# A change to a kernel

A Trainium2 kernel in raw Bass. Each change is traced through the code before it is run; then its result is given, and at the end why.

## The inputs

The reference program's inputs, by name, type and shape:

~~~text
x: float32 [16, 64, 512]
ctx_4096: float32 [16, 64, 512]
pos_BxS2: int32 [16, 64]
mask_BxSxS2_ik0: int32 [16, 64, 64]
L0_attn_w_attn: float32 [512, 1536]
L0_attn_b_attn: float32 [1536]
L0_attn_w_proj: float32 [512, 512]
L0_attn_b_proj: float32 [512]
L0_xattn_Wq: float32 [512, 4096]
L0_xattn_Wk: float32 [512, 1024]
L0_xattn_Wv: float32 [512, 1024]
L0_xattn_Wo: float32 [4096, 512]
L0_ffn_base_W: float32 [512, 512]
L0_ffn_router_W: float32 [8, 512]
L0_ffn_lora_A: float32 [8, 512, 16]
L0_ffn_lora_B: float32 [8, 16, 512]
L1_attn_wq: float32 [4096, 512]
L1_attn_wk: float32 [1024, 512]
L1_attn_wv: float32 [1024, 512]
L1_attn_wo: float32 [512, 4096]
L1_xattn_Wq: float32 [512, 512]
L1_xattn_bq: float32 [512]
L1_xattn_Wk: float32 [512, 512]
L1_xattn_bk: float32 [512]
L1_ffn_gate_q: int32 [1376, 512]
L1_ffn_gate_scale: float32 [1376]
L1_ffn_gate_A: float32 [512, 32]
L1_ffn_gate_B: float32 [32, 1376]
L1_ffn_up_q: int32 [1376, 512]
L1_ffn_up_scale: float32 [1376]
L1_ffn_up_A: float32 [512, 32]
L1_ffn_up_B: float32 [32, 1376]
L1_ffn_down_q: int32 [512, 1376]
L1_ffn_down_scale: float32 [512]
L1_ffn_down_A: float32 [1376, 32]
L1_ffn_down_B: float32 [32, 512]
~~~

## The kernel

This version passes the check below. Parts that the changes do not touch are left out, as marked.

~~~python
import math
from contextlib import ExitStack
import concourse.bass as bass
import numpy as np
from concourse import mybir
F32 = mybir.dt.float32
F32R = mybir.dt.float32r
I32 = mybir.dt.int32
U32 = mybir.dt.uint32
ALU = mybir.AluOpType
ACT = mybir.ActivationFunctionType
AXX = mybir.AxisListType.X
P = 128
B, S, D = 16, 64, 512
TOK = B * S
NT = TOK // P
KC = D // P
HALF = TOK // 2
NH, HD = 32, 128
KVH = 8
GROUP = NH // KVH
NPAIR = KVH // 2
A_HD = D // NH
WINDOW = S + TOK + S
EXPERTS, RANK = 8, 16
INNER, LR_RANK = 1376, 32
NI = -(-INNER // P)
# ... lines 28 to 33 left out
def f32(ap):
    return ap.bitcast(F32)
def build_program(nc, io):
    ctx = ExitStack()
    def sb(stack, name, shape, dt=F32):
        return stack.enter_context(nc.sbuf_tensor("sb_" + name, shape, dt))
    def sem(name):
        return ctx.enter_context(nc.semaphore(name))
# ... lines 42 to 46 left out
    bankA = [ctx.enter_context(nc.psum_tensor(f"bankA{i}", [P, 512], F32)) for i in range(2)]
    bankT = [ctx.enter_context(nc.psum_tensor(f"bankT{i}", [P, 512], F32)) for i in range(2)]
    bankY = [ctx.enter_context(nc.psum_tensor(f"bankY{i}", [P, 512], F32)) for i in range(2)]
    bankO = ctx.enter_context(nc.psum_tensor("bankO", [P, 2, 512], F32))
# ... lines 51 to 59 left out
    def product(out, pairs, start=True, stop=True):
# ... lines 61 to 63 left out
    def three(lhs, rhs):
        return [(lhs[0], rhs[0]), (lhs[0], rhs[1]), (lhs[1], rhs[0])]
    def window(kt, b, *lead):
        at = S + b * S - (S if b % 2 == 0 else 0)
# ... lines 68 to 77 left out
    def ln_roots(act, n, g):
        first, end = LN_GROUPS[g]
        act.wait_ge(ln_mean, n * NT + end)
        nc.scalar.activation(rstd[:, first:end], moments[:, first:end, 1], ACT.Sqrt, bias=epsilon[:]).then_inc(ln_sqrt, 1)
# ... lines 82 to 110 left out
    def ln_low_parts(dve, n, tiles=range(NT)):
# ... lines 112 to 115 left out
    def ln_high_parts(act, n, tiles=range(NT)):
# ... lines 117 to 120 left out
    def ln_tensor(pe, n, tiles=range(4, NT)):
        for t in tiles:
# ... lines 123 to 125 left out
            for k in range(KC):
                done = nc.tensor.transpose(ln_banks[t][:, k * P:(k + 1) * P], xtok[:, t, k * P:(k + 1) * P], ident[:])
# ... lines 128 to 155 left out
    y_ready = sem("A_yready"); y_done = sem("A_ydone")
    with ExitStack() as mem:
# ... lines 158 to 161 left out
        V = sb(mem, "AV", [P, KC, B, P])
# ... lines 163 to 175 left out
        pt = [sb(mem, f"Apt{i}", [P, D]) for i in range(2)]
# ... lines 177 to 199 left out
        with nc.Block() as block:
# ... lines 201 to 232 left out
            def _(pool):
# ... lines 234 to 236 left out
                for n, x in enumerate(order):
# ... lines 238 to 250 left out
                    nc.gpsimd.tensor_tensor(dst[1], at, f32(dst[0]), ALU.subtract).then_inc(w_low, 1)
# ... lines 252 to 265 left out
            def _(pe):
                for k in range(KC):
                    pe.wait_ge(in_low, k + 1)
                    for i in range(4):
                        if k == 0 and i < 2:
                            pe.wait_ge(w_low, order.index(("qk", i)) + 1)
                        done = product(kqbank[i], three([w[:, i % 2, k, :] for w in wqk], [w[:, k, i // 2 * HALF:(i // 2 + 1) * HALF] for w in xT]), start=k == 0, stop=k == KC - 1)
                        if k == KC - 1:
                            done.then_inc(a_ready, 1)
                def values(t):
                    if t >= 2:
                        v_drained(pe, t - 2)
                    for k in range(KC):
                        if t == 0:
                            pe.wait_ge(w_low, order.index(("v", k)) + 1)
                        done = product(bankT[t % 2][:], three([w[:, k, t * P:(t + 1) * P] for w in xT], [w[:, k, :] for w in wbig]), start=k == 0, stop=k == KC - 1)
                    done.then_inc(a_ready, 1)
                def project(c, i, chunks):
# ... lines 284 to 292 left out
                    done = product(bankY[a][:], [x for k in chunks for x in three([w[:, a, k, :] for w in wqk], [w[:, k, cols] for w in xT])],
                                   start=0 in chunks, stop=KC - 1 in chunks)
                    if KC - 1 in chunks:
                        done.then_inc(a_ready, 1)
                def scores(n):
# ... lines 298 to 303 left out
                    for a in range(2):
                        done = nc.tensor.matmul(bankA[n % 2][:, a * 256:(a + 1) * 256], qz[h][:, pr, 2 * a:2 * a + 2, :].rearrange("p f s -> p (f s)"),
                                                kd[h][:, 2 * pr + a].rearrange("p j k -> p (j k)"), start=True, stop=True)
                    done.then_inc(s_ready, 1)
                def attend(n):
                    c, bp_ = n // NT, n % NT
                    if n == 0:
                        pe.wait_ge(v_zero, 2)
                        v_drained(pe, 3)
                        v_drained(pe, NT - 1)
                        pe.wait_ge(k_moved, 6)
                        pe.wait_ge(q_done, 6)
                    if n >= LAST_CHUNK + 2:
                        pe.wait_ge(o_low, n - 1 - LAST_CHUNK)
                    elif n >= 2:
                        pe.wait_ge(o_done, n - 1)
                    pe.wait_ge(pt_done, n + 1)
                    for a in range(2):
                        for e in range(2):
                            for jj in range(2):
                                b, m = 2 * bp_ + e, jj + (0 if a == e else 2)
                                at = (2 * a + jj) * P + e * S
                                done = nc.tensor.matmul(bankO[32 * m:32 * m + 32, n % 2, e * S:(e + 1) * S], V[:, c, b, 32 * m:32 * m + 32],
                                                        pt[n % 2][:, at:at + S], start=True, stop=True)
                    done.then_inc(o_ready, 1)
# ... lines 329 to 337 left out
                def output_last(t):
                    pe.wait_ge(o_low, t + 1)
                    product(bankY[t % 2][:], three([w[:, KC - 1, :] for w in oS[t % 2]], [w[:, KC - 1, :] for w in wbig]), start=False).then_inc(y_ready, 1)
# ... lines 341 to 345 left out
                for n in range(UNITS):
                    pe.wait_ge(st["prob"], n + 1)
                    if n >= 2:
                        pe.wait_ge(pt_done, n - 1)
                    else:
                        v_drained(pe, NT - 2 + n)
                    for i in range(4):
                        done = nc.tensor.transpose(bankT[n % 2][:, i * P:(i + 1) * P], sc[n % 3][:, 2 * i:2 * i + 2, :].rearrange("p j k -> p (j k)"), ident[:])
                    done.then_inc(t_ready, 1)
# ... lines 355 to 366 left out
            def _(act):
                for k in range(KC):
                    act.wait_ge(in_xT[k], 16)
                    nc.scalar.activation(xT[0][:, k, :], rawx[:, k, :], ACT.Copy).then_inc(in_high, 1)
                def values(t):
                    act.wait_ge(a_ready, 4 + t + 1)
                    for e in range(2):
                        for j, rows in enumerate((LOW, HIGH)):
                            nc.scalar.activation(V[rows, :, 2 * t + e, :].rearrange("p c (m j d) -> p c m j d", j=2, d=A_HD)[:, :, :, j, :],
                                                 bankT[t % 2][e * S:(e + 1) * S].rearrange("p (c m j d) -> p c m j d", c=KC, j=2, d=A_HD)[:, :, :, j, :],
                                                 ACT.Copy).then_inc(v_late, 1)
                def keys(c, h):
# ... lines 379 to 388 left out
                    for j in range(4):
                        nc.scalar.activation(kd[h][:, :, j, :], kt[:].rearrange("p r e s -> p (r e) s"), ACT.Copy, scale=own[:, j:j + 1]).then_inc(k_done, 1)
# ... lines 391 to 402 left out
                def move(n):
                    c, t = n // NT, n % NT
                    act.wait_ge(o_ready, n + 1)
                    src = bankO[:, n % 2, 0:P]
                    if n < LAST_CHUNK:
                        nc.scalar.activation(V[:, c - 1, t, :] if c else first_o[:, t, :], src, ACT.Identity, bias=bv[:, c:c + 1]).then_inc(o_done, 1)
                    else:
                        if t >= 2:
                            act.wait_ge(y_ready, t - 1)
                        nc.scalar.activation(oS[t % 2][0][:, c, :], src, ACT.Identity, bias=bv[:, c:c + 1]).then_inc(o_high, 1)
                def split_early(t):
                    if t >= 2:
                        act.wait_ge(y_ready, t - 1)
                    act.wait_ge(o_done, LAST_CHUNK - NT + t + 1)
                    nc.scalar.activation(oS[t % 2][0][:, 0, :], first_o[:, t, :], ACT.Copy).then_inc(e_high, 1)
                    nc.scalar.activation(oS[t % 2][0][:, 1:KC - 1, :], V[:, 0:KC - 2, t, :], ACT.Copy).then_inc(e_high, 1)
# ... lines 419 to 429 left out
                for n in range(UNITS):
                    act.wait_ge(t_ready, n + 1)
                    if n >= 2:
                        act.wait_ge(o_ready, n - 1)
                    nc.scalar.activation(pt[n % 2][:], bankT[n % 2][:], ACT.Copy).then_inc(pt_done, 1)
                    if n:
                        move(n - 1)
                    if n == UNITS - 2:
                        ln_roots(act, 0, 0)
# ... lines 439 to 448 left out
            def _(dve):
                nc.vector.memset(v_blocks(LOW, 1), 0.0).then_inc(v_zero, 1)
                for k in range(KC):
                    dve.wait_ge(in_high, k + 1)
                    nc.vector.tensor_tensor(xT[1][:, k, :], rawx[:, k, :], f32(xT[0][:, k, :]), ALU.subtract).then_inc(in_low, 1)
                def values(t):
                    dve.wait_ge(a_ready, 4 + t + 1)
                    for e in range(2):
                        for j, rows in enumerate((LOW, HIGH)):
                            nc.vector.tensor_copy(V[rows, :, 2 * t + e, :].rearrange("p c (m j d) -> p c m j d", j=2, d=A_HD)[:, :, :, j, :],
                                                  bankT[t % 2][e * S:(e + 1) * S].rearrange("p (c m j d) -> p c m j d", c=KC, j=2, d=A_HD)[:, :, :, j, :]).then_inc(v_early, 1)
                def front(n):
# ... lines 461 to 470 left out
                    nc.vector.tensor_tensor(s3, s3, mx[:, n % 2, :].unsqueeze(2).to_broadcast([P, HEADS, S]), ALU.subtract).then_inc(st["sub"], 1)
# ... lines 472 to 481 left out
                def low_early(t):
                    dve.wait_ge(e_high, 2 * (t + 1))
                    if t >= 2:
                        dve.wait_ge(y_ready, t - 1)
                    nc.vector.tensor_tensor(oS[t % 2][1][:, 0, :], first_o[:, t, :], f32(oS[t % 2][0][:, 0, :]), ALU.subtract).then_inc(e_low, 1)
                    nc.vector.tensor_tensor(oS[t % 2][1][:, 1:KC - 1, :], V[:, 0:KC - 2, t, :], f32(oS[t % 2][0][:, 1:KC - 1, :]), ALU.subtract).then_inc(e_low, 1)
                def low_last(t):
                    dve.wait_ge(o_high, t + 1)
                    nc.vector.scalar_tensor_tensor(oS[t % 2][1][:, KC - 1, :], bankO[:, t % 2, 0:P], bv[:, KC - 1:KC], f32(oS[t % 2][0][:, KC - 1, :]),
                                                   ALU.add, ALU.subtract).then_inc(o_low, 1)
                    dve.wait_ge(o_low, t + 1)
                def residual(t):
                    dve.wait_ge(y_ready, t + 1)
                    dve.wait_ge(pbias, t + 1)
                    nc.vector.tensor_tensor(xtok[:, t, :], xtok[:, t, :], bankY[t % 2][:], ALU.add).then_inc(y_done, 1)
                    dve.wait_ge(y_done, t + 1)
                    ln_follow(dve, 0, t)
# ... lines 499 to 507 left out
                for n in range(UNITS):
# ... lines 509 to 513 left out
                    if LAST_CHUNK < n < UNITS - 1:
                        residual(n - LAST_CHUNK - 1)
                low_last(NT - 1)
                residual(NT - 2)
                residual(NT - 1)
    SLOTS = 2 * NT
    KEYS_AT = SLOTS - 3
    VALUES_AT = {10: 4, 12: 5, 14: 6, 15: 7}
    def slot_banks(u, final):
        banks = []
        if u + 2 < SLOTS or not final:
            banks.append(("S", u + 2))
        if u in VALUES_AT and not final:
            banks.append(("V", VALUES_AT[u]))
        if u + 6 < SLOTS or not final:
            banks.append(("Q", u + 6))
        if u == KEYS_AT and not final:
            banks += [("K", n) for n in range(4, 8)]
        return banks
    def late(u):
        return u % 4 == 2
    START = [("V", n) for n in range(4)] + [("K", n) for n in range(4)] + [("Q", n) for n in range(4)] + [("Q", 4), ("S", 0), ("S", 1), ("Q", 5)]
    TURN = [x for u in range(SLOTS) for x in slot_banks(u, False)]
    LAST = [x for u in range(SLOTS) for x in slot_banks(u, True)]
# ... lines 538 to 543 left out
    class Part:
        def __init__(self, it, order, blocks):
            started = order is not START
            self.it, self.order, self.blocks, self.final = it, order, blocks, order is LAST
            self.banks, self.qks, self.weights = it * TURN_BANKS, it * TURN_QK, it * len(TURN_BLOCKS)
# ... lines 549 to 560 left out
        def unit(self, u):
            return self.it * SLOTS + u
    assert not any(len(x) % 2 for x in (START, TURN, LAST, START_BLOCKS, TURN_BLOCKS, LAST_BLOCKS))
    group_names = ("w_high", "w_low", "padded", "a_ready", "swapped", "roped", "turned", "qk_done", "v_done",
                   "t_ready", "pt_done", "o_ready", "o_high", "o_low", "wo_used", "y_ready", "y_done")
    group_sems = [raw_of["G"], softmax_stages("G")] + [sem("G_" + name) for name in group_names]
    tabled = sem("G_tabled"); flipped = sem("G_flipped"); bounded = sem("G_bounded"); in_bound = sem("G_inbound")
    def grouped_attention(tag, norm, first, source, rope, following):
        w_raw, st, w_high, w_low, padded, a_ready, swapped, roped, turned, qk_done, v_done, \
            t_ready, pt_done, o_ready, o_high, o_low, wo_used, y_ready, y_done = group_sems
        final = first + NPAIR - 1
        with ExitStack() as mem:
            with ExitStack() as early:
                sb(early, f"{tag}rows", [P, NT, 2 * P])
                mask = sb(early, f"{tag}mask", [P, NT, P], I32); hidden = sb(early, f"{tag}hidden", [P, NT, P])
            qT = sb(mem, f"{tag}qT", [P, B, GROUP, S])
            wk = [sb(mem, f"{tag}wk{i}", [P, 2, KC, HD], F32R) for i in range(2)]
            wv = [sb(mem, f"{tag}wv{i}", [P, KC, 2 * HD], F32R) for i in range(2)]
            wq = [sb(mem, f"{tag}wq{i}", [P, GROUP, KC, HD], F32R) for i in range(2)]
            wo = [sb(mem, f"{tag}wo{i}", [P, GROUP, D], F32R) for i in range(2)]
            kt = sb(mem, f"{tag}kt", [P, 2, WINDOW])
# ... lines 582 to 588 stand in the diff
                table = sb(mem, f"{tag}table", [P, 2, TOK]); bound = sb(mem, f"{tag}bound", [P, NT, P])
            else:
                bound = sb(mem, f"{tag}bound", [P, P])
            bound_of = lambda u: bound[:, u % NT, :] if rope else bound[:]
            def halves(pair, pattern):
                flat = [w[:].rearrange(pattern) for w in pair]
                return [[f[:, i * BLK:(i + 1) * BLK] for f in flat] for i in range(2)]
            dst = {"k": [w[:].rearrange("p h k n -> p (h k n)") for w in wk], "v": [w[:].rearrange("p k n -> p (k n)") for w in wv]}
# ... lines 597 to 602 stand in the diff
                    turn(Part(it, TURN, TURN_BLOCKS))
                turn(Part(final, LAST, LAST_BLOCKS))
            with nc.Block() as block:
                @block.sync
                def _(sp):
                    if rope:
                        sp.dma_start(mask[:], io["mask"]).then_inc(in_bound, 16)
                    else:
                        sp.dma_start(bound[:], io["causal"]).then_inc(in_bound, 16)
                    def load(part):
                        for n in range(len(part.blocks)):
                            at = part.weights + n
                            if part.order is START and n < NRAW:
# ... lines 616 to 622 left out
                def _(pool):
                    part = Part(first, START, START_BLOCKS)
                    for n, name in enumerate(START_BLOCKS):
# ... lines 626 to 628 left out
                        nc.gpsimd.tensor_tensor(dst[name][1], raw[n % 2][:], f32(dst[name][0]), ALU.subtract).then_inc(w_low, 1)
# ... lines 630 to 632 left out
                def _(pe):
                    if first == 0:
                        pe.sem_inc(wo_used, 1)
                    ln_tensor(pe, norm)
                    def flip(*tiles):
                        for t in tiles:
                            if t >= 2:
                                pe.wait_ge(tabled, t - 1)
                            for i in range(2):
                                done = nc.tensor.transpose(bankO[:, t % 2, i * P:(i + 1) * P], table_rows[:, t, i * P:(i + 1) * P], ident[:])
                            done.then_inc(flipped, 1)
                    def wait_drained(part, x):
                        kind, n = x
                        if kind == "S":
                            pe.wait_ge(st["masked"], part.unit(n) + 1)
                        elif kind == "V":
                            pe.wait_ge(v_done, part.it * 4 + n + 1)
                        else:
                            pe.wait_ge(roped if rope else qk_done, part.qk(x) + 1)
                    def take(part, x):
# ... lines 653 to 655 left out
                        elif part.order is not START:
                            wait_drained(part, ("Q", 5) if at else ("S", 1))
                            if at == 0:
                                wait_drained(part, ("V", 3))
                        return bankA[part.buffer(x)]
                    def project(part, x):
                        bank, (kind, n) = take(part, x), x
                        if part.order is START and not (rope and kind in "KV"):
                            tiles = {"V": max(2 * n + 2, 4), "K": NT // 2 * (n % 2 + 1), "Q": NT // 2 * (n // 4 + 1), "S": NT // 2}[kind]
                            pe.wait_ge(ln_low, norm * NT + tiles)
                        if kind == "K":
# ... lines 667 to 670 left out
                            cols = slice(n % 2 * HALF, (n % 2 + 1) * HALF)
                            done = product(bank[:], [x for k in range(KC) for x in three([w[:, n // 2 % 2, k, :] for w in wk], [s[:, k, cols] for s in source])])
                        elif kind == "Q":
                            if n % 8 in (0, 2):
                                pe.wait_ge(w_low, part.block({0: "q0", 2: "q1", 8: "q0", 10: "q1", 16: "q2", 18: "q3"}[n]))
                            cols = slice(n // 4 % 2 * HALF, (n // 4 % 2 + 1) * HALF)
                            done = product(bank[:], [x for k in range(KC) for x in three([w[:, n % 4, k, :] for w in wq], [s[:, k, cols] for s in xT])])
                        elif kind == "V":
                            if n % 4 == 0:
                                pe.wait_ge(w_low, part.block("v"))
                            for t in (n % 4 * 2, n % 4 * 2 + 1):
                                done = product(bank[:, t % 2 * 256:t % 2 * 256 + 256],
                                               [x for k in range(KC) for x in three([s[:, k, t * P:(t + 1) * P] for s in source], [w[:, k, :] for w in wv])])
                        else:
                            t, j = n % NT, n // NT % 2
                            if n % 4 == 0:
                                needed = ("K", 7) if n == SLOTS else ("Q", n // NT * 8 + (3 if t == 0 else 7))
                                pe.wait_ge(qk_done, part.qk(needed) + 1)
                            for hp in range(2):
                                for b in range(2):
                                    at = (hp * 2 + b) * P
                                    done = nc.tensor.matmul(bank[:, at:at + P], qT[:, 2 * t + b, 2 * hp:2 * hp + 2, :].rearrange("p h q -> p (h q)"),
                                                            window(kt, 2 * t + b, slice(None), j), start=True, stop=True)
                        done.then_inc(a_ready, 1)
                    def output(part, u):
                        if u % NT == 0:
# ... lines 697 to 708 stand in the diff
                        for x in START:
                            if rope and x == ("V", 0):
                                pe.wait_ge(ln_low, norm * NT + 4)
                            if rope and x[0] == "V":
                                flip(2 * x[1], 2 * x[1] + 1)
                            project(part, x)
                    def turn(part):
                        for u in range(SLOTS):
                            banks = slot_banks(u, part.final)
                            pe.wait_ge(st["prob"], part.unit(u) + 1)
                            pe.wait_ge(pt_done, part.unit(u) + 1)
                            for hp in range(2):
                                done = nc.tensor.transpose(bankT[u % 2][:, hp * P:(hp + 1) * P], sc[u % 4][:, hp].rearrange("p b k -> p (b k)"), ident[:])
# ... lines 722 to 743 stand in the diff
                def projected(u, final):
                    return [("Q", u + 5)] * (u % NT > 0 and (u + 5 < SLOTS or not final)) + [("K", n) for n in range(4, 8) if u == KEYS_AT + 1 and not final]
                def projected_last(u, final):
                    return [("Q", u + 6)] * (u % NT == NT - 1 and (u + 6 < SLOTS or not final))
                def half_of(x):
                    kind, n = x
                    h = n % 2 if kind == "K" else n // 4 % 2
                    if kind == "K":
                        return kt[:, n // 2 % 2, S + h * HALF:S + h * HALF + HALF].rearrange("p (b s) -> p b s", s=S), h
                    return qT[:, h * B // 2:(h + 1) * B // 2, n % 4, :], h
                @block.scalar
                def _(act):
                    ln_high_parts(act, norm)
                    if first == 0:
                        act.sem_inc(pt_done, 2)
                    def queries_or_keys(part, x):
                        act.wait_ge(a_ready, part.bank(x) + 1)
                        if rope:
                            if part.order is not START or only_qk(START).index(x) >= 2:
                                act.wait_ge(qk_done, part.qk(x) - 1)
                            for i in range(2):
                                nc.scalar.activation(sw[part.swap(x)][64 * i:64 * i + 64, :], bankA[part.buffer(x)][64 - 64 * i:P - 64 * i, :], ACT.Copy).then_inc(swapped, 1)
                        else:
                            nc.scalar.activation(half_of(x)[0], bankA[part.buffer(x)][:].rearrange("p (b s) -> p b s", s=S), ACT.Copy).then_inc(qk_done, 1)
                    def values(part, n):
                        act.wait_ge(a_ready, part.bank(("V", n)) + 1)
                        i = n % 4 * 2
                        nc.scalar.activation(V[:, i:i + 2, :].rearrange("p t n -> p (t n)"), bankA[part.buffer(("V", n))][:], ACT.Copy).then_inc(v_done, 1)
                    def exp(part, u):
                        act.wait_ge(st["sub"], part.unit(u) + 1)
                        flat = sc[u % 4][:].rearrange("p a b k -> p (a b k)")
                        nc.scalar.activation(flat, flat, ACT.Exp, scale=HD ** -0.5).then_inc(st["exp"], 1)
                    def weights_high(part, name):
# ... lines 777 to 779 left out
                        if name in ("o0", "o2"):
                            act.wait_ge(wo_used, part.it * 2 + (1 if name == "o0" else 2))
                        elif name in ("o1", "o3"):
                            act.wait_ge(y_done, part.it * SLOTS + (2 if name == "o1" else NT + 2))
# ... lines 784 to 787 left out
                        nc.scalar.activation(dst[name][0], raw[n % 2][:], ACT.Copy).then_inc(w_high, 1)
                    def start(part):
                        for x in START:
                            if x[0] == "V":
                                values(part, x[1])
                            elif x[0] == "S":
# ... lines 794 to 798 left out
                    def turn(part):
                        for u in range(SLOTS):
                            banks = projected(u, part.final)
                            if len(banks) > 1:
                                for x in banks:
                                    queries_or_keys(part, x)
                            if u % NT == 0:
                                weights_high(part, "o2" if u else "o0")
                            act.wait_ge(t_ready, part.unit(u) + 1)
                            nc.scalar.activation(pt[u % 2][:], bankT[u % 2][:, 0:GROUP * S], ACT.Copy).then_inc(pt_done, 1)
                            if u % NT == 0:
                                weights_high(part, "o3" if u else "o1")
                            if late(u - 1) and (u + 1 < SLOTS or not part.final):
# ... lines 812 to 830 stand in the diff
                @block.vector
                def _(dve):
                    ln_low_parts(dve, norm)
                    if first == 0:
                        dve.sem_inc(o_low, 1)
                        dve.sem_inc(y_done, 2)
                    dve.wait_ge(in_bound, 16 * (first // NPAIR + 1))
                    if rope:
                        def to_table(*tiles):
                            for t in tiles:
                                dve.wait_ge(flipped, t + 1)
                                nc.vector.tensor_copy(table[:, :, t * P:(t + 1) * P], bankO[:, t % 2, 0:2 * P].rearrange("p (a c) -> p a c", a=2)).then_inc(tabled, 1)
                        to_table(0, 1)
                        nc.vector.tensor_scalar(hidden[:], mask[:], 0, -1.0e9 * HD ** 0.5, ALU.is_equal, ALU.mult).then_inc(bounded, 1)
# ... lines 845 to 852 left out
                    def rotate(part, *banks):
                        for x in banks:
                            to, h = half_of(x)
                            half, b = slice(h * HALF, (h + 1) * HALF), sw[part.swap(x)]
# ... lines 857 to 865 left out
                    def front(part, u):
# ... lines 867 to 869 left out
                        nc.vector.tensor_tensor(s3, bankA[part.buffer(("S", u))][:].rearrange("p (a c) -> p a c", a=2)[:, :, S:S + P],
                                                bound_of(u).unsqueeze(1).to_broadcast([P, 2, P]), ALU.min).then_inc(st["masked"], 1)
                        yield
                        dve.wait_ge(st["masked"], part.unit(u) + 1)
                        nc.vector.tensor_reduce(mx[:, u % 2, :], s4, AXX, ALU.max).then_inc(st["max"], 1)
                        yield
                        dve.wait_ge(st["max"], part.unit(u) + 1)
                        nc.vector.tensor_tensor(s4, s4, mx[:, u % 2, :].unsqueeze(2).to_broadcast([P, 4, S]), ALU.subtract).then_inc(st["sub"], 1)
                    def back(part, u):
                        s4 = sc[u % 4][:].rearrange("p a b k -> p (a b) k")
                        dve.wait_ge(st["exp"], part.unit(u) + 1)
                        nc.vector.tensor_reduce(sm[:, u % 2, :], s4, AXX, ALU.add).then_inc(st["sum"], 1)
                        yield
                        dve.wait_ge(st["sum"], part.unit(u) + 1)
                        nc.vector.reciprocal(ri[:, u % 2, :], sm[:, u % 2, :]).then_inc(st["inv"], 1)
                        yield
                        dve.wait_ge(st["inv"], part.unit(u) + 1)
                        nc.vector.tensor_tensor(s4, s4, ri[:, u % 2, :].unsqueeze(2).to_broadcast([P, 4, S]), ALU.mult).then_inc(st["prob"], 1)
                    def residual(part, u):
                        t = u % NT
                        dve.wait_ge(y_ready, part.unit(u) + 1)
                        nc.vector.tensor_tensor(xtok[:, t, :], xtok[:, t, :], bankY[u % 2][:], ALU.add).then_inc(y_done, 1)
                        if part.final and u >= NT:
                            dve.wait_ge(y_done, part.unit(u) + 3)
                            ln_follow(dve, norm + 1, t)
                    def weights_low(part, name):
# ... lines 896 to 899 left out
                        nc.vector.tensor_tensor(dst[name][1], raw[n % 2][:], f32(dst[name][0]), ALU.subtract).then_inc(w_low, 1)
                    def start(part):
                        if rope:
                            in_turns(rotate(part, *only_qk(START)[:8]))
                        in_turns(rotate(part, ("Q", 4)) if rope else None, front(part, 0))
                        in_turns(front(part, 1), back(part, 0))
                        if rope:
                            in_turns(rotate(part, ("Q", 5)))
                    def turn(part):
                        for u in range(SLOTS):
                            banks = projected(u, part.final)
                            scores = front(part, u + 2) if u + 2 < SLOTS or not part.final else None
                            if u % NT == 0:
                                weights_low(part, "o2" if u else "o0")
# ... lines 914 to 924 stand in the diff
                                weights_low(part, SPLIT_AT[u])
# ... lines 926 to 931 stand in the diff
                                residual(part, u)
                    run(dve, start, turn)
    grouped_attention("B", 0, 0, cT, True, (raw_of["C"], [(raw[0][:], io["war"]), (raw[1][:], io["wb"][:, 0:BLK])]))
    def block_loader(sp, blocks, raw, w_raw, w_low):
        for n, (src, rows, cols, *_) in enumerate(blocks):
            if n >= NRAW:
                sp.wait_ge(w_low, n - NRAW + 1)
                sp.dma_start(raw[n % NRAW][0:rows, 0:cols], src).then_inc(w_raw[n % NRAW], 16)
    def split_block(pool, n, rows, cols, dst, raw, w_raw, w_high, w_low):
        src = raw[n % NRAW][0:rows, 0:cols]
        pool.wait_ge(w_raw[n % NRAW], 16 * (n // NRAW + 1))
        high_part(dst[0], src).then_inc(w_high, 1)
        pool.wait_ge(w_high, n + 1)
        nc.gpsimd.tensor_tensor(dst[1], src, f32(dst[0]), ALU.subtract).then_inc(w_low, 1)
    w_raw = raw_of["C"]; w_high = sem("C_whigh"); w_low = sem("C_wlow")
    small = sem("C_small"); a_ready = sem("C_aready"); a_done = sem("C_adone"); route = sem("C_route"); route_exp = sem("C_rexp")
    t_ready = sem("C_tready"); m_high = sem("C_mhigh"); m_low = sem("C_mlow"); y_ready = sem("C_yready"); y_done = sem("C_ydone")
    ER = EXPERTS * RANK
    with ExitStack() as mem:
# ... lines 951 to 954 left out
        earlier = sb(mem, "Cearlier", [P, EXPERTS, EXPERTS])
# ... lines 956 to 958 left out
        ybank = [bankY[0][:], bankY[1][:], bankO[:, 0, :], bankO[:, 1, :]]
# ... lines 960 to 963 left out
        with nc.Block() as block:
# ... lines 965 to 970 left out
            def _(pool):
                for n, (_, rows, cols, dst) in enumerate(blocks):
                    split_block(pool, n, rows, cols, dst, raw, w_raw, w_high, w_low)
            @block.tensor
            def _(pe):
                tok = lambda t: slice(t * P, (t + 1) * P)
                ln_tensor(pe, 1)
                pe.wait_ge(w_low, 1)
                for t in range(NT):
# ... lines 980 to 982 left out
                    product(bankA[t % 2][:, 0:256], [x for k in range(KC) for x in three([s[:, k, tok(t)] for s in xT], [w[:, k, :] for w in war])]).then_inc(a_ready, 1)
                def dense(t):
                    if t >= 4:
                        pe.wait_ge(y_done, t - 3)
                    product(ybank[t % 4], [x for k in range(KC) for x in three([s[:, k, tok(t)] for s in xT], [w[:, k, :] for w in wb])], stop=False)
                def experts(t):
                    product(ybank[t % 4], three([m[:, tok(t)] for m in mT], [w[:] for w in wup]), start=False).then_inc(y_ready, 1)
# ... lines 990 to 994 left out
                for t in range(NT):
                    done = nc.tensor.transpose(bankT[t // 4][:, t % 4 * P:(t % 4 + 1) * P], mid[:, t, :], ident[:])
                    if t % 4 == 3:
                        done.then_inc(t_ready, 1)
# ... lines 999 to 1010 left out
            def _(act):
                ln_high_parts(act, 1)
                for t in range(NT):
                    act.wait_ge(a_ready, t + 1)
                    nc.scalar.activation(mid[:, t, :], bankA[t % 2][:, 0:ER], ACT.Copy).then_inc(a_done, 1)
                    nc.scalar.activation(lg[:, t, :], bankA[t % 2][:, ER:ER + EXPERTS], ACT.Copy).then_inc(a_done, 1)
                act.wait_ge(route, 2)
                nc.scalar.activation(pr[:].rearrange("p t e -> p (t e)"), pr[:].rearrange("p t e -> p (t e)"), ACT.Exp).then_inc(route_exp, 1)
                for h in range(2):
                    act.wait_ge(t_ready, h + 1)
                    nc.scalar.activation(mT[0][:, h * HALF:(h + 1) * HALF], bankT[h][:], ACT.Copy).then_inc(m_high, 1)
                ln_roots(act, 2, 0)
                ln_rest(act, 2)
            def add(dve, t):
                dve.wait_ge(y_ready, t + 1)
# ... lines 1026 to 1029 left out
            def _(dve):
                ln_low_parts(dve, 1)
                wide = lambda v: v[:].unsqueeze(2).to_broadcast([P, NT, EXPERTS])
                pairs = [P, NT, EXPERTS, EXPERTS]
# ... lines 1034 to 1041 left out
                nc.vector.tensor_tensor(pr[:], lg[:], wide(top), ALU.subtract).then_inc(route, 1)
# ... lines 1043 to 1047 left out
                other, own = pr[:].unsqueeze(2).to_broadcast(pairs), pr[:].unsqueeze(3).to_broadcast(pairs)
# ... lines 1049 to 1060 left out
                for h in range(2):
                    dve.wait_ge(m_high, h + 1)
                    nc.vector.tensor_tensor(mT[1][:, h * HALF:(h + 1) * HALF], bankT[h][:], f32(mT[0][:, h * HALF:(h + 1) * HALF]), ALU.subtract).then_inc(m_low, 1)
# ... lines 1064 to 1068 left out
    t_ready = sem("E_tready"); p_high = sem("E_phigh"); p_low = sem("E_plow"); y_ready = sem("E_yready"); y_done = sem("E_ydone")
    with ExitStack() as mem:
# ... lines 1071 to 1083 left out
        with nc.Block() as block:
# ... lines 1085 to 1091 left out
            def _(pool):
                for n, (_, rows, cols, dst) in enumerate(blocks):
                    split_block(pool, n, rows, cols, dst, raw, w_raw, w_high, w_low)
            @block.tensor
            def _(pe):
                def pieces(*numbers):
                    for n in numbers:
# ... lines 1099 to 1107 left out
                        cols = slice(h * HALF, (h + 1) * HALF)
                        product(bankA[n % 2][:], [x for k in range(KC) for x in three([w[:, m, k, :] for w in w2[a]], [s[:, k, cols] for s in (xT, cT)[a]])]).then_inc(a_ready, 1)
                def scores(u):
                    pe.wait_ge(q_done, 8 * (u + 1))
                    for j in range(4):
                        tok = slice((4 * u + j) * P, (4 * u + j + 1) * P)
                        done = product(bankO[:, u, j * P:(j + 1) * P], [(qk[0][:, m, tok], qk[1][:, m, tok]) for m in range(KC)])
                    done.then_inc(s_ready, 1)
                def flip(u):
                    pe.wait_ge(st["prob"], u + 1)
                    for j in range(4):
                        done = nc.tensor.transpose(bankT[u][:, j * P:(j + 1) * P], sc[u][:, j, :], ident[:])
                    done.then_inc(t_ready, 1)
                def attend(*tiles):
                    for t in tiles:
                        if t == 0:
                            pe.wait_ge(w_low, 8)
                        pe.wait_ge(p_low, t // 4 + 1)
                        if t >= 2:
                            pe.wait_ge(y_done, t - 1)
                        product(bankY[t % 2][:], three([p[:, t, :] for p in pT], [f[:, t, :] for f in ft])).then_inc(y_ready, 1)
# ... lines 1129 to 1143 left out
            def _(act):
# ... lines 1145 to 1153 left out
                def high(u):
                    act.wait_ge(t_ready, u + 1)
                    nc.scalar.activation(pT[0][:, 4 * u:4 * u + 4, :].rearrange("p t k -> p (t k)"), bankT[u][:], ACT.Copy).then_inc(p_high, 1)
# ... lines 1157 to 1168 left out
            def _(dve):
                wide = lambda u: mx[:, u, :].unsqueeze(2).to_broadcast([P, 4, P])
                def front(u):
                    dve.wait_ge(s_ready, u + 1)
                    nc.vector.tensor_tensor(sc[u][:], bankO[:, u, :].rearrange("p (t k) -> p t k", t=4), same[:].unsqueeze(1).to_broadcast([P, 4, P]), ALU.min).then_inc(st["masked"], 1)
# ... lines 1174 to 1176 left out
                    nc.vector.tensor_tensor(sc[u][:], sc[u][:], wide(u), ALU.subtract).then_inc(st["sub"], 1)
# ... lines 1178 to 1184 left out
                def low(u):
                    dve.wait_ge(p_high, u + 1)
                    part = [p[:, 4 * u:4 * u + 4, :].rearrange("p t k -> p (t k)") for p in pT]
                    nc.vector.tensor_tensor(part[1], bankT[u][:], f32(part[0]), ALU.subtract).then_inc(p_low, 1)
                def residual(*tiles):
                    for t in tiles:
                        dve.wait_ge(y_ready, t + 1)
                        nc.vector.tensor_tensor(xtok[:, t, :], xtok[:, t, :], bankY[t % 2][:], ALU.add).then_inc(y_done, 1)
                        dve.wait_ge(y_done, t + 1)
                        ln_follow(dve, 4, t, early=1)
# ... lines 1195 to 1210 left out
    y_ready = sem("F_yready"); y_scaled = sem("F_yscaled"); y_sum = sem("F_ysum"); y_done = sem("F_ydone")
    NU = NI * 2
    with ExitStack() as mem:
# ... lines 1214 to 1239 left out
        with nc.Block() as block:
# ... lines 1241 to 1247 left out
            def _(pool):
                for n, (_, rows, cols, kind, dst, i) in enumerate(blocks):
# ... lines 1250 to 1252 left out
                    elif kind == "pairs":
# ... lines 1254 to 1257 left out
                        nc.gpsimd.tensor_tensor(dst[1], wide, f32(dst[0]), ALU.subtract).then_inc(w_low, 1)
                    elif kind == "stack":
# ... lines 1260 to 1263 left out
                        nc.gpsimd.tensor_tensor(dst[low], src[low], f32(dst[low]), ALU.subtract).then_inc(w_low, 1)
# ... lines 1265 to 1272 left out
            def _(pe):
                ln_tensor(pe, 4)
                pe.wait_ge(w_low, 1)
                for h in range(2):
                    cols = slice(h * HALF, (h + 1) * HALF)
                    pe.wait_ge(ln_low, 4 * NT + NT // 2 * (h + 1))
                    product(bankO[0:2 * LR_RANK, h, :], [x for k in range(KC) for x in three([w[:, k, :] for w in a_gu], [s[:, k, cols] for s in xT])]).then_inc(lr_ready, 1)
# ... lines 1280 to 1294 left out
                for last in (False, True):
# ... lines 1296 to 1299 left out
                    for h in range(2):
                        cols = slice(h * HALF, (h + 1) * HALF)
                        done = product(bankA[h][0:2 * LR_RANK, :], [(a_d[:, i].rearrange("p a n -> p (a n)"), s[:, i, cols]) for i in ([NI - 1] if last else range(NI - 1)) for s in hT],
                                       start=not last, stop=last)
                        if last:
                            done.then_inc(d_ready, 1)
                pe.wait_ge(w_low, len(blocks))
                for t in range(NT):
# ... lines 1308 to 1313 left out
                    nc.tensor.matmul(bankT[t % 2][:], stack[0][:, tok], b_d[:], start=True, stop=True).then_inc(y_ready, 1)
            R0, R1, R2 = (slice(LR_RANK * i, LR_RANK * (i + 1)) for i in range(3))
            @block.scalar
            def _(act):
                ln_high_parts(act, 4)
                act.wait_ge(small, 34)
                for h in range(2):
                    cols = slice(h * HALF, (h + 1) * HALF)
                    act.wait_ge(lr_ready, h + 1)
                    for dst, src in ((stack[0][R0, cols], R0), (stack[0][R2, cols], R0), (stack[1][R1, cols], R1), (stack[1][R2, cols], R1)):
                        nc.scalar.activation(dst, bankO[src, h, :], ACT.Copy, scale=LR).then_inc(lr_high, 1)
                for n in range(NU):
# ... lines 1326 to 1329 left out
                    nc.scalar.activation(gs[h], sets[h][0], ACT.Copy, scale=scale[:, 0, i:i + 1]).then_inc(scaled, 1)
# ... lines 1331 to 1333 left out
                    nc.scalar.activation(us[h][:], sets[h][3], ACT.Copy).then_inc(scaled, 1)
# ... lines 1335 to 1337 left out
                    nc.scalar.activation(hT[0][:, i, h * HALF:(h + 1) * HALF], us[h][:], ACT.Copy).then_inc(h_high, 1)
                for h in range(2):
                    cols = slice(h * HALF, (h + 1) * HALF)
                    act.wait_ge(d_ready, h + 1)
                    nc.scalar.activation(us[h][R0, :], bankA[h][R1, :], ACT.Copy, scale=LR).then_inc(d_moved, 1)
                for h in range(2):
                    cols = slice(h * HALF, (h + 1) * HALF)
                    act.wait_ge(d_sum, h + 1)
                    for dst in (R0, R2):
                        nc.scalar.activation(stack[0][dst, cols], us[h][R0, :], ACT.Copy).then_inc(lr_high, 1)
# ... lines 1348 to 1421 left out
        for it in range(NPAIR):
# ... lines 1423 to 1475 left out
~~~

## The check

Each version is built for the chip and then run in the instruction-level simulator with its race detector on. The run must end, and the outputs must be finite and agree with the reference within bounds. A version can fail by a data race, a semaphore race, a deadlock, NaN or inf, wrong values, a read of memory that it has not written, or a refusal by the build. The simulator fills memory that was never written with NaN and refuses most reads of bytes that still belong to an earlier tile.

## Change 1, to the kernel above

~~~diff
--- before.py
+++ after.py
@@ -582,7 +582,7 @@
             V = sb(mem, f"{tag}V", [P, NT, 2 * HD])
             sc = [sb(mem, f"{tag}sc{i}", [P, 2, 2, S]) for i in range(4)]
             pt = [sb(mem, f"{tag}pt{i}", [P, GROUP * S]) for i in range(2)]
-            oT = [[sb(mem, f"{tag}oT{i}{p}", [P, GROUP, 2, S], F32R) for p in range(2)] for i in range(2)]
+            oT = [sb(mem, f"{tag}oT{p}", [P, 2, GROUP, 2, S], F32R) for p in range(2)]
             mx = sb(mem, f"{tag}mx", [P, 2, 4]); sm = sb(mem, f"{tag}sm", [P, 2, 4]); ri = sb(mem, f"{tag}ri", [P, 2, 4])
             if rope:
                 sw = [sb(mem, f"{tag}sw{i}", [P, HALF]) for i in range(2)]
@@ -597,6 +597,14 @@
             for i, (q, o) in enumerate(zip(halves(wq, "p h k n -> p (h k n)"), halves(wo, "p h n -> p (h n)"))):
                 dst[f"q{i}"] = dst[f"q{i + 2}"] = q
                 dst[f"o{i}"] = dst[f"o{i + 2}"] = o
+            def side(v):
+                return slice(v % 2 * GROUP * S, (v % 2 + 1) * GROUP * S)
+            def of_pair(i):
+                return oT[i][:].rearrange("p v h b q -> p b (v h) q")
+            def of_unit(i, v):
+                return oT[i][:, v % 2].rearrange("p h b q -> p b h q")
+            pair_bank = bankO[:].rearrange("p b (h q) -> p b h q", q=S)
+            unit_bank = lambda v: bankO[:, :, side(v)].rearrange("p b (h q) -> p b h q", q=S)
             def run(engine, start, turn):
                 start(Part(first, START, START_BLOCKS))
                 with engine.Fori(first, final) as it:
@@ -697,12 +705,22 @@
                             pe.wait_ge(w_low, part.block("o3" if u else "o1"))
                         pe.wait_ge(o_low, part.unit(u) + 2)
                         pe.wait_ge(y_done, part.unit(u) + 1)
-                        pairs = [x for h in range(GROUP) for x in three([o[:, h].rearrange("p b q -> p (b q)") for o in oT[u % 2]], [w[:, h, :] for w in wo])]
+                        pairs = [x for h in range(GROUP) for x in three([o[:, u % 2, h].rearrange("p b q -> p (b q)") for o in oT], [w[:, h, :] for w in wo])]
                         if u % NT == NT - 1:
                             product(bankY[u % 2][:], pairs[:len(pairs) // 2], stop=False).then_inc(wo_used, 1)
                             product(bankY[u % 2][:], pairs[len(pairs) // 2:], start=False).then_inc(y_ready, 1)
                         else:
                             product(bankY[u % 2][:], pairs).then_inc(y_ready, 1)
+                    def attend(part, u):
+                        if u < NT:
+                            pe.wait_ge(v_done, part.it * 4 + u // 2 + 1)
+                        pe.wait_ge(pt_done, part.unit(u) + 3)
+                        pe.wait_ge(o_low, part.unit(u))
+                        for v in (u - 1, u):
+                            for b in range(2):
+                                rows = slice(S * b, S * b + S)
+                                done = nc.tensor.matmul(bankO[:, b, side(v)], V[rows, v % NT, v // NT * HD:(v // NT + 1) * HD], pt[v % 2][rows, :], start=True, stop=True)
+                            done.then_inc(o_ready, 1)
                     def start(part):
                         if rope:
                             pe.wait_ge(gathered, 16 * NT)
@@ -722,22 +740,18 @@
                             done.then_inc(t_ready, 1)
                             if banks and banks[0][0] == "S" and not late(u):
                                 project(part, banks[0])
-                            if late(u):
-                                output(part, u - 1)
-                            if u < NT and u % 2 == 0:
-                                pe.wait_ge(v_done, part.it * 4 + u // 2 + 1)
-                            pe.wait_ge(pt_done, part.unit(u) + 3)
-                            pe.wait_ge(o_low, part.unit(u) + 1)
-                            for b in range(2):
-                                rows = slice(S * b, S * b + S)
-                                done = nc.tensor.matmul(bankO[:, b, 0:GROUP * S], V[rows, u % NT, u // NT * HD:(u // NT + 1) * HD], pt[u % 2][rows, :], start=True, stop=True)
-                            done.then_inc(o_ready, 1)
-                            if u % NT and not late(u):
-                                output(part, u - 1)
+                            ending = part.final and u == SLOTS - 1
+                            if u % NT >= 2 and not ending:
+                                output(part, u - 2)
+                            if u % 2:
+                                attend(part, u)
+                            if ending:
+                                output(part, u - 2)
                             for x in banks:
                                 if x[0] != "S" or late(u):
                                     project(part, x)
                             if u % NT == NT - 1:
+                                output(part, u - 1)
                                 output(part, u)
                     run(pe, start, turn)
                     ln_tensor(pe, norm + 1, EARLY)
@@ -812,19 +826,24 @@
                                 exp(part, u + 1)
                             if len(banks) == 1:
                                 queries_or_keys(part, banks[0])
-                            act.wait_ge(o_ready, part.unit(u) + 1)
-                            nc.scalar.activation(oT[u % 2][0][:].rearrange("p h b q -> p b h q"),
-                                                 bankO[:, :, 0:GROUP * S].rearrange("p b (h q) -> p b h q", h=GROUP), ACT.Copy).then_inc(o_high, 1)
                             if not late(u) and (u + 2 < SLOTS or not part.final):
                                 exp(part, u + 2)
+                            if part.final and u == SLOTS - 1:
+                                act.wait_ge(o_ready, part.unit(u) + 1)
+                                nc.scalar.activation(of_unit(0, u - 1), unit_bank(u - 1), ACT.Copy).then_inc(o_high, 1)
+                                ln_roots(act, norm + 1, 0)
+                                act.wait_ge(y_ready, part.unit(u - 2) + 1)
+                                act.wait_ge(o_low, part.unit(u - 1) + 2)
+                                nc.scalar.activation(of_unit(0, u), unit_bank(u), ACT.Copy).then_inc(o_high, 1)
+                            elif u % 2:
+                                act.wait_ge(o_ready, part.unit(u) + 1)
+                                nc.scalar.activation(of_pair(0), pair_bank, ACT.Copy).then_inc(o_high, 2)
                             if u in VALUES_AT and not part.final:
                                 values(part, VALUES_AT[u])
                             if u in SPLIT_AT:
                                 weights_high(part, SPLIT_AT[u])
                             for x in projected_last(u, part.final):
                                 queries_or_keys(part, x)
-                            if part.final and u == SLOTS - 2:
-                                ln_roots(act, norm + 1, 0)
                             if part.final and u == SLOTS - 1:
                                 ln_rest(act, norm + 1)
                     run(act, start, turn)
@@ -914,11 +933,15 @@
                             in_turns(rotate(part, *banks) if rope and banks else None,
                                      None if late(u) else scores,
                                      back(part, u + 1) if u + 1 < SLOTS or not part.final else None)
-                            if u % NT >= 2:
-                                residual(part, u - 2)
-                            dve.wait_ge(o_high, part.unit(u) + 1)
-                            nc.vector.tensor_tensor(oT[u % 2][1][:].rearrange("p h b q -> p b h q"), bankO[:, :, 0:GROUP * S].rearrange("p b (h q) -> p b h q", h=GROUP),
-                                                    f32(oT[u % 2][0][:]).rearrange("p h b q -> p b h q"), ALU.subtract).then_inc(o_low, 1)
+                            if u % NT >= 3:
+                                residual(part, u - 3)
+                            if part.final and u == SLOTS - 1:
+                                for v in (u - 1, u):
+                                    dve.wait_ge(o_high, part.unit(v) + 1)
+                                    nc.vector.tensor_tensor(of_unit(1, v), unit_bank(v), f32(of_unit(0, v)), ALU.subtract).then_inc(o_low, 1)
+                            elif u % 2:
+                                dve.wait_ge(o_high, part.unit(u) + 1)
+                                nc.vector.tensor_tensor(of_pair(1), pair_bank, f32(of_pair(0)), ALU.subtract).then_inc(o_low, 2)
                             if u % NT == 0:
                                 weights_low(part, "o3" if u else "o1")
                             if u in SPLIT_AT:
@@ -926,6 +949,7 @@
                             if late(u):
                                 in_turns(scores)
                             if u % NT == NT - 1:
+                                residual(part, u - 2)
                                 residual(part, u - 1)
                                 if rope:
                                     in_turns(rotate(part, *projected_last(u, part.final)))
~~~

### Trace

1. The hunks, in order.
- `oT` becomes two tensors `[P, 2, GROUP, 2, S]` (high, low), with the unit slot as dim 1. The bytes are unchanged.
- New views `side`, `of_pair`, `of_unit`, `pair_bank`, `unit_bank` over `oT` and `bankO`.
- `output` reads `o[:, u % 2, h]`. New `attend` writes `bankO` for units u-1 and u, waits on `v_done`, `pt_done`, `o_low`, and increments `o_ready` twice.
- PE `turn`: `output(u - 2)`, `attend` on odd u, an extra `output(u - 1)` at the end of each group of NT.
- ScalarE `turn`: the copy to `oT[0]` runs on odd u with `o_high` +2. The last unit is split in two, and `ln_roots` moves between the two copies.
- VectorE `turn`: `residual(u - 3)`, a pair subtract with `o_low` +2, a split last unit, an extra `residual(u - 2)`.

2. Shapes. S=64, GROUP=4, NT=8, SLOTS=16. `side(0)` is 0:256 and `side(1)` is 256:512, each inside one 512-column bank. `pair_bank` is [P,2,8,64], with column v*256+h*64+q, and `of_pair` is [P,2,8,64] with `(v h)` adjacent in memory, so the indices match. Three free dims, one PSUM input per VectorE op. Two `start=True` matmuls share a bank in disjoint columns. The Trainium skill (PSUM — Partial Sum Buffer) states that the first-matmul flag clears bits and leaves data, so `side(0)` survives.

3. Starting counts, U = `part.unit(u)` (lines left out; taken as `it*16+u`). Pre-increments: `pt_done` 2, `o_low` 1, `y_done` 2, `wo_used` 1. After unit U: `pt_done` = U+3, `o_ready` and `o_high` = U+1, `o_low` = U+2.

4. Is `pt` overwritten before `attend` reads it? ScalarE writes `pt[u % 2]` after `t_ready` U+1 only. `attend(1)` reads `pt[0]` and `pt[1]`. In turn 1 ScalarE waits `o_ready` ≥ 2, which needs both increments, before turn 2 writes `pt[0]`. `attend` waits `pt_done` U+3, that is `pt[1]` written, and passes through count U+2 for `pt[0]`. Both directions are ordered.

5. Is `bankO` rewritten while it is read? `attend(1)` at it=0 waits `o_low` ≥ 1, the pre-increment. `attend(3)` waits ≥ 3: pair (0,1) lifts `o_low` from 1 to 3. `attend(15)` waits 15, pair (12,13). The subtract itself waits `o_high` U+1, so the ScalarE read is also finished. ScalarE and VectorE read `bankO` in turn: ScalarE's next copy follows `attend(u+2)`, which follows VectorE.

6. `V`. `attend(1)` waits `v_done` it*4+1, covering tiles 0 and 1; `attend(7)` waits it*4+4. `values` at u=10 writes tiles 0,1, last read by `attend(9)`; ScalarE waited `o_ready` in turn 9. u=12 follows `attend(11)`, u=14 `attend(13)`, and u=15 sits after the `o_ready` wait of turn 15. No overwrite runs ahead of its reader.

7. Is `oT` overwritten while `output` reads it? The pair copy at u=3 writes both slots, read by `output(0)` (PE turn 2) and `output(1)` (PE turn 3, before `attend(3)`). The copy waits `o_ready` ≥ 4, raised by a later matmul. The Trainium skill (PSUM — Partial Sum Buffer) states that matmuls start and complete in program order. At u=9, `output(6)` and `output(7)` were issued in turn 7. `output(v)` waits `o_low` U+2: v=0 needs 2 and v=1 needs 3, both met by the jump to 3. Only one increment crosses each value.

8. Coverage and `bankY`. PE outputs per group: 0..5 at u=2..7, then 6, 7. Residuals: 0..4 at u=3..7, then 5, 6, and 7 on the unchanged line. `output(v)` waits `y_done` U+1, which is `residual(v-2)`. `output(2)` in PE turn 4 needs `residual(0)`, VectorE turn 3, which needs `output(0)` from turn 2. `output(5)` in turn 7 needs `residual(3)`, VectorE turn 6. `output(6)` needs `residual(4)` and the pair subtract, VectorE turn 7; `output(7)` needs `residual(5)`, which follows. VectorE's `back(u+1)` needs `exp(u+1)`, issued in ScalarE turn u-1 or u before the `o_ready` wait. No cycle appears here.

9. `wo`. `weights_high("o0")` waits `wo_used`, raised after the first half of `output(7)`, which follows `output(6)`. `"o1"` waits `y_done` it*16+2, `"o3"` it*16+10, the count after `residual(7)`. Both still hold. The `w_low` wait stays in `output(0)`/`output(8)`, now in turn 2 and 10.

10. The ending, final part, u=15, U0 = unit(0). PE order: `attend(15)`, `output(13)`, `output(14)`, `output(15)`. ScalarE copies unit 14 into slot 0 after `o_ready` U0+16; slot 0 was last read by `output(12)` in turn 14. The copy of unit 15 into slot 1 waits `y_ready` U0+14, which is `output(13)` complete, and `o_low` U0+16, VectorE's unit 14 read of both banks. VectorE's unit 15 subtract waits `o_high` U0+16. VectorE's writes to `oT[1]` slot 1 therefore also follow `output(13)`. Bank accesses alternate strictly.

11. Can `ln_roots(act, norm + 1, 0)` block? It waits `ln_mean` ≥ n*8+`end` of `LN_GROUPS[0]`, which is left out, as is `ln_follow`. Before the change it ran at the end of turn 14, before ScalarE wrote `pt` for unit 15. VectorE could then reach `residual(12)` in turn 14, and in turn 15 `residual(13)`, since `output(13)` was in PE turn 14. So `end` could be at most 6. Now, with ScalarE held at `ln_roots`: VectorE turn 15 runs `residual(12)` (tile 4, needs `output(12)`, issued), subtracts unit 14, then waits `o_high` U0+16, which ScalarE raises only after `ln_roots`. `residual(13)` lies behind that wait. Tiles 0..4 are reachable, so `end` ≤ 5 passes and `end` = 6 would hang. Part A calls `ln_roots(act, 0, 0)` at `n == UNITS - 2`, before `pt` of the last unit; the printed residual line there runs `residual(n - LAST_CHUNK - 1)` only for n < UNITS-1, giving tiles up to 5, and that line alone bounds `end` no tighter. `ln_tensor` defaults to `range(4, NT)`, which hints at a split at 4 but does not state `LN_GROUPS`. The printed lines show no cycle.

12. Loop boundary. In a non-final turn 15, `exp(u + 2)` now precedes the pair copy; it needs `front(17)` from VectorE turn 15, placed before the `o_high` wait. `front(17)` needs `("S", 17)`, projected in PE turn 15 before `attend`. For `late(u)`, u is even and no copy occurs. `attend(1)` of the next trip waits `o_low` U0+17, reached by pair (14,15). The `tabled` reads of `bankO` precede VectorE's softmax work that PE waits on through `st["prob"]`.

13. Weighing. No printed line gives a certain fault. The riskiest new access is ScalarE's write of slot 1 at the ending against `output(13)`, closed by `act.wait_ge(y_ready, part.unit(u - 2) + 1)`; the bank conflict beside it is closed by `act.wait_ge(o_low, part.unit(u - 1) + 2)`. The remaining risks are a hang if the unseen group end is 6, and the unseen PE waits in `take`. The forecast is a pass.

Verdict before the run: it passes the check (chance of passing: 77 in 100).

### Result

The version passed the check. It also gave the right result on a Trainium2 chip.

## Why change 1 passed

A near version failed with a data race:

~~~text
PsumBankConflict: PSUM bank conflict (core 0): PE WRITE(bankO) and the earlier PE WRITE(bankO) both use PSUM bank 6, partitions 0-31, and nothing orders them: the earlier instruction is PE instruction #1129 and engine PE is only synchronized with PE instructions through #1124. PSUM collision: two Tensor Engine matmuls from different row tiles (stationary operands at SBUF partitions 0 and 64, tiling mode 64x128) write the same PSUM bank quadrant (partitions 0-127 and 0-127) without ordering. The PE array runs different row tiles of one tiling mode concurrently; on trn2 this is NRT error 1004 (PSUM_COLLISION) at 4 or more fp32 columns per matmul and silently wrong sums at 1-2 columns.
[cut]
~~~

From that version to this one (the hunks that bear on the fault; 4 others are left out):

~~~diff
--- before.py
+++ after.py
@@ -598,6 +598,12 @@
                 dst[f"q{i}"] = dst[f"q{i + 2}"] = q
                 dst[f"o{i}"] = dst[f"o{i + 2}"] = o
-            def side(b):
-                return slice(b * GROUP * S, (b + 1) * GROUP * S)
+            def side(v):
+                return slice(v % 2 * GROUP * S, (v % 2 + 1) * GROUP * S)
+            def of_pair(i):
+                return oT[i][:].rearrange("p v h b q -> p b (v h) q")
+            def of_unit(i, v):
+                return oT[i][:, v % 2].rearrange("p h b q -> p b h q")
+            pair_bank = bankO[:].rearrange("p b (h q) -> p b h q", q=S)
+            unit_bank = lambda v: bankO[:, :, side(v)].rearrange("p b (h q) -> p b h q", q=S)
             def run(engine, start, turn):
                 start(Part(first, START, START_BLOCKS))
@@ -711,10 +717,9 @@
                         pe.wait_ge(pt_done, part.unit(u) + 3)
                         pe.wait_ge(o_low, part.unit(u))
-                        for i in range(2):
-                            for v, b in ((u - 1, i), (u, 1 - i)):
+                        for v in (u - 1, u):
+                            for b in range(2):
                                 rows = slice(S * b, S * b + S)
-                                done = nc.tensor.matmul(bankO[:, v % 2, side(b)], V[rows, v % NT, v // NT * HD:(v // NT + 1) * HD], pt[v % 2][rows, :], start=True, stop=True)
-                                if i:
-                                    done.then_inc(o_ready, 1)
+                                done = nc.tensor.matmul(bankO[:, b, side(v)], V[rows, v % NT, v // NT * HD:(v // NT + 1) * HD], pt[v % 2][rows, :], start=True, stop=True)
+                            done.then_inc(o_ready, 1)
                     def start(part):
                         if rope:
~~~

The exposed place is the matmul in `attend`. With `rows = slice(S * b, S * b + S)`, b=0 takes its operands from partitions 0..63 and b=1 from 64..127, two different row tiles. The output `bankO[:, b, side(v)]` picks the bank by b, so each row tile owns one bank and units u-1 and u share it in columns 0:256 and 256:512. The passing kernel had the same protection in `bankO[:, b, 0:GROUP * S]`.

The near version wrote `bankO[:, v % 2, side(b)]`, so one bank received both row tiles. Its order `((u - 1, i), (u, 1 - i))` alternated the banks but put no wait between the two writes to one bank. The message names two PE writes to `bankO`, bank 6, with stationary operands at SBUF partitions 0 and 64; these are likely the b=0 and b=1 matmuls of one unit.

The rule comes from the message and agrees with the Trainium skill (PSUM — Partial Sum Buffer): different row tiles may not write one bank quadrant at the same time, and software must order them. That page's program order for matmuls covers start and completion; the message shows it does not prevent overlap. The near version on a chip: not run.

The trace in hindsight. Step 9 pairs the wrong count: `"o0"` waits `wo_used` it*2+1, which is the pre-increment at it=0 and otherwise the first half of `output(15)` of the trip before; the first half of `output(7)` raises the count that `"o2"` waits for. Its conclusion stands, since `output(15)` follows `output(14)` as `output(7)` follows `output(6)`. Step 2 recorded that the two units share a bank in disjoint columns, but tested only the first-matmul flag; it did not ask which row tile writes which bank, the point on which the near version failed. Step 13 therefore ranked the ending's waits above it. Steps 5, 7, 8 and 10 recount correctly and carried the forecast. Step 3 called the lines of `part.unit` left out, but `return self.it * SLOTS + u` is printed, and the form it took is the right one; step 11 rested on the unseen `LN_GROUPS` and `ln_follow`; steps 12 and 13 on the unseen waits in `take`. The run ended, so the hang at `ln_roots` does not occur, and the chip run gave the right result.

To carry over. When a change packs more matmul outputs into a PSUM bank, list for each matmul the start partition of its operands and the bank it writes. Matmuls from different row tiles of one tiling mode must not write the same PSUM bank quadrant without a wait or an explicit drain between them; different banks need neither.
